# A change to a kernel

A Trainium2 kernel in Tile for eight cores. Each change is traced through the code before it is run; then its result is given, and at the end why.

## The inputs

From the reference program:

~~~python
kernel_name = 'mk_seq_postln_d1_jaxref_r4_9d5e8f'
~~~

The reference program's inputs, by name, type and shape, before any split over the cores:

~~~text
L0_attn_hidden_states: bfloat16 [1, 2048, 512]
L0_attn_Wq: bfloat16 [512, 2048]
L0_attn_bq: bfloat16 [2048]
L0_attn_Wcmp: bfloat16 [512, 1]
L0_attn_bcmp: bfloat16 [1]
L0_attn_Wk: bfloat16 [512, 128]
L0_attn_bk: bfloat16 [128]
L0_attn_Wv: bfloat16 [512, 128]
L0_attn_bv: bfloat16 [128]
L0_attn_Wlk: bfloat16 [512, 2048]
L0_attn_blk: bfloat16 [2048]
L0_attn_Wlv: bfloat16 [512, 2048]
L0_attn_blv: bfloat16 [2048]
L0_attn_qn_w: bfloat16 [128]
L0_attn_kn_w: bfloat16 [128]
L0_attn_Wo: bfloat16 [2048, 512]
L0_attn_bo: bfloat16 [512]
L0_ffn_gate_w: bfloat16 [16, 512]
L0_ffn_expert_bias: bfloat16 [16]
L0_ffn_w1: bfloat16 [16, 512, 352]
L0_ffn_w2: bfloat16 [16, 352, 512]
L0_ffn_w3: bfloat16 [16, 512, 352]
L0_ffn_sw1: bfloat16 [512, 704]
L0_ffn_sw2: bfloat16 [704, 512]
L0_ffn_sw3: bfloat16 [512, 704]
~~~

## The kernel

This version passes the check below.

~~~python
from concourse import mybir
import concourse.bass as bass
import numpy as np
import ml_dtypes
A = mybir.AluOpType
ACT = mybir.ActivationFunctionType
X = mybir.AxisListType.X
BF = mybir.dt.bfloat16
F = mybir.dt.float32
ALL = ("core_a", "core_b", "hbm")
RG = [list(range(8))]
NEG = -1e30
NT = 16
NA = 14
def input_shard_spec():
    col = (None, ALL)
    return {
        "L0_attn_Wq": col,
        "L0_attn_Wlk": col,
        "L0_attn_Wlv": col,
        "L0_attn_bq": (ALL,),
        "L0_attn_blk": (ALL,),
        "L0_attn_blv": (ALL,),
    }
def _tables():
    half = 32
    inv = 1.0 / 10000.0 ** (np.arange(half, dtype=np.float32) * np.float32(2.0 / 64))
    inv = inv.astype(np.float32)
    def cs(pos):
        ang = pos.astype(np.float32)[..., None] * inv
        c, s = np.cos(ang), np.sin(ang)
        cc = np.concatenate([c, c], -1)
        ss = np.concatenate([-s, s], -1)
        return cc, ss
    p = np.arange(128)[:, None]
    cc, ss = cs(np.arange(NT)[None, :] * 128 + p)
    ce, se = cs((np.arange(4)[None, :] * 128 + p + 1) * 4 - 1)
    return cc, ss, ce, se
def kernel(tc, ins, outs):
    nc = tc.nc
    out = outs[0][:]
    bf = ml_dtypes.bfloat16
    g = {k[3:]: v[:] for k, v in ins.items()}
    x = g["attn_hidden_states"][0]
    def inline(a, name):
        return nc.inline_tensor(np.ascontiguousarray(a), name=name)
    ccn, ssn, cen, sen = _tables()
    q_ = np.arange(128)[:, None]
    k_ = np.arange(128)[None, :]
    mprev = np.where(k_ >= q_, 0.0, NEG)
    mcur = np.where(k_ <= q_, 0.0, NEG)
    cmask = np.where(np.arange(32)[None, :] * 4 + 3 <= q_, 0.0, NEG)
    bmask = (q_ // 4 == np.arange(32)[None, :]).astype(np.float32)
    e0 = np.zeros((128, 128)); e0[0] = 1.0
    ident = np.eye(128)
    cb = np.concatenate([ident, 0.5 * ident, e0, mprev, mcur, cmask, bmask], 1).astype(bf)
    cb_d = inline(cb, "cb")
    tabd = inline(np.stack([ccn, ssn], 2).astype(np.float32), "tab")
    tabed = inline(np.stack([cen, sen], 2).astype(np.float32), "tabe")
    idf_d = inline(np.eye(128, dtype=np.float32), "idf")
    pid = nc.sync.partition_id()
    tt, ts = nc.vector.tensor_tensor, nc.vector.tensor_scalar
    def collective(o, i, **kw):
        with tc.collective(replica_groups=RG, shared_outs=[o], sems=1) as cc:
            (r,) = cc.sems
            n = cc.remote_dma_broadcast_einops(o, i, remote_sem=r, **kw)
            cc.wait_inc(r, n, acquire=[o])
    with (
        tc.sbuf_pool(name="keep", bufs=1) as K,
        tc.sbuf_pool(name="kwk", bufs=2) as KW,
        tc.tile_pool(name="dr", bufs=1, space=bass.MemoryType.DRAM) as DR,
        tc.psum_pool(name="ps", bufs=1) as PS,
    ):
        def pR(shape, dt=F):
            return PS.tile(shape, dt, tag="R", bufs=3, name="pR")
        def pS(shape, dt=F):
            return PS.tile(shape, dt, tag="S", bufs=2, name="pS")
        def pQ(shape, dt=F):
            return PS.tile(shape, dt, tag="Q", bufs=2, name="pQ")
        def pL(shape, dt=F):
            return PS.tile(shape, dt, tag="L", bufs=1, name="pL")
        cbt = K.tile([128, cb.shape[1]], BF, name="cbt")
        ide, idh, e0t = cbt[:, 0:128], cbt[:, 128:256], cbt[:, 256:384]
        mloc, cmk, bmk = cbt[:, 384:640], cbt[:, 640:672], cbt[:, 672:704]
        idf = K.tile([128, 128], F, name="idf")
        mhalf = K.tile([128, 8], F, name="mhalf")
        wo = K.tile([128, 16, 512], BF, name="wo")
        w1a = K.tile([128, 4, 2816], BF, name="w1a")
        w3a = K.tile([128, 4, 2816], BF, name="w3a")
        w2a = K.tile([128, NA, 512], BF, name="w2a")
        s1 = K.tile([128, 4, 704], BF, name="s1")
        s3 = K.tile([128, 4, 704], BF, name="s3")
        s2 = K.tile([128, 6, 512], BF, name="s2")
        rctx = [K.tile([128, 8, 256], BF, name=f"rctx{r}") for r in range(2)]
        xres = K.tile([128, 2, 512], BF, name="xres")
        bot = K.tile([128, 512], BF, name="bot")
        gw = K.tile([16, 512], BF, name="gw")
        gwT = K.tile([128, 4, 16], F, name="gwT")
        eb = K.tile([128, 16], BF, name="eb")
        x1, x1T, cwb = [], [], []
        def post_tiles(P, r):
            x1.append(P.tile([128, 512], F, name=f"x1_{r}"))
            x1T.append(P.tile([128, 4, 128], BF, name=f"x1T{r}"))
            cwb.append(P.tile([128, 16, 128], BF, name=f"cwb{r}"))
        post_tiles(K, 0)
        cwd = [DR.tile([16, 128], BF, name=f"cwd{r}") for r in range(2)]
        w2v = g["ffn_w2"].rearrange("e h d -> (e h) d").rearrange("(k p) d -> p k d", p=128)
        def layernorm(o, s):
            st6 = KW.tile([128, 6], F, tag="st6", name="st6")
            mv = KW.tile([128, 2], F, tag="mv", name="mv")
            rs = KW.tile([128, 1], F, tag="rs", name="rs")
            nc.vector.bn_stats(out=st6[:], in_=s)
            nc.vector.bn_aggr(out=mv[:], in_=st6[:])
            ts(out=rs[:], in0=mv[:, 1:2], scalar1=1e-5, scalar2=None, op0=A.add)
            nc.gpsimd.tensor_tensor(out=rs[:], in0=rs[:], in1=mhalf[:, 0:1], op=A.pow)
            ts(out=o, in0=s, scalar1=mv[:, 0:1], scalar2=rs[:], op0=A.subtract, op1=A.mult)
        def post(r):
            p = pR([128, 512]) if r else pQ([128, 512])
            for R_ in range(8):
                for h in range(2):
                    nc.tensor.matmul(p[:], lhsT=rctx[r][:, R_, 128 * h:128 * h + 128], rhs=wo[:, 2 * R_ + h], start=(R_ == 0 and h == 0), stop=False)
                if R_ % 2:
                    yield
            nc.tensor.matmul(p[:], lhsT=e0t, rhs=bot[:], start=False, stop=True)
            sres = KW.tile([128, 512], F, tag="sres", bufs=1, name="sres")
            tt(out=sres[:], in0=p[:], in1=xres[:, r], op=A.add)
            layernorm(x1[r][:], sres[:])
            yield
            pt = pR([128, 4, 128])
            for k in range(4):
                nc.tensor.transpose(pt[:, k], x1[r][:, 128 * k:128 * k + 128], idf[:])
            x1Tf = KW.tile([128, 4, 128], F, tag="x1Tf", bufs=1, name="x1Tf")
            nc.scalar.copy(out=x1T[r][:], in_=pt[:])
            nc.vector.tensor_copy(out=x1Tf[:], in_=pt[:])
            yield
            pg = pR([128, 16])
            for k in range(4):
                nc.tensor.matmul(pg[:], lhsT=x1Tf[:, k], rhs=gwT[:, k], start=(k == 0), stop=(k == 3))
            sc = KW.tile([128, 16], F, tag="sc", name="sc")
            ts(out=sc[:], in0=pg[:], scalar1=-80.0, scalar2=-1.0, op0=A.max, op1=A.mult)
            nc.scalar.activation(out=sc[:], in_=sc[:], func=ACT.Exp)
            ts(out=sc[:], in0=sc[:], scalar1=1.0, scalar2=None, op0=A.add)
            nc.vector.reciprocal(out=sc[:], in_=sc[:])
            sb = KW.tile([128, 16], F, tag="sb", name="sb")
            tt(out=sb[:], in0=sc[:], in1=eb[:], op=A.add)
            gp = KW.tile([128, 8], F, tag="gp", name="gp")
            nc.vector.memset(gp[:], NEG)
            nc.vector.reduce_max(out=gp[:, 0:4], in_=sb[:].rearrange("p (a b) -> p a b", b=4), axis=X)
            t8 = KW.tile([128, 8], F, tag="t8", name="t8")
            nc.vector.max(out=t8[:], in_=gp[:])
            gm = KW.tile([128, 4], F, tag="gm", name="gm")
            ts(out=gm[:], in0=gp[:, 0:4], scalar1=t8[:, 1:2], scalar2=None, op0=A.is_ge)
            ts(out=gm[:], in0=gm[:], scalar1=1e30, scalar2=NEG, op0=A.mult, op1=A.add)
            sb4 = sb[:].rearrange("p (a b) -> p a b", b=4)
            tt(out=sb4, in0=sb4, in1=gm[:].unsqueeze(2).to_broadcast([128, 4, 4]), op=A.add)
            t82 = KW.tile([128, 8], F, tag="t82", name="t82")
            nc.vector.max(out=t82[:], in_=sb[:])
            den = KW.tile([128, 1], F, tag="den", name="den")
            cw = KW.tile([128, 16], F, tag="cw", name="cw")
            nc.vector.scalar_tensor_tensor(out=cw[:], in0=sb[:], scalar=t82[:, 3:4], in1=sc[:], op0=A.is_ge, op1=A.mult, accum_out=den[:])
            nc.vector.reciprocal(out=den[:], in_=den[:])
            ts(out=cw[:], in0=cw[:], scalar1=den[:], scalar2=None, op0=A.mult)
            yield
            pcw = pR([16, 128])
            nc.tensor.transpose(pcw[:], cw[:], idf[:])
            cwT = KW.tile([16, 128], BF, tag="cwT", name="cwT")
            nc.vector.tensor_copy(out=cwT[:], in_=pcw[:])
            nc.sync.dma_start(out=cwd[r][:], in_=cwT[:])
            nc.sync.dma_start(out=cwb[r][:], in_=cwd[r][:].partition_broadcast(128))
        with (
            tc.sbuf_pool(name="att", bufs=1) as T,
            tc.sbuf_pool(name="wk", bufs=2) as W,
        ):
            wqkv = T.tile([128, 4, 768], BF, name="wqkv")
            wkv = T.tile([128, 4, 256], BF, name="wkv")
            wc = T.tile([128, 4, 1], BF, name="wc")
            brow = T.tile([128, 768 + 256], BF, name="brow")
            wn = T.tile([128, 2, 128], BF, name="wn")
            wn2 = T.tile([128, 2, 2, 64], F, name="wn2")
            ckT = T.tile([128, 512], BF, name="ckT")
            cv = T.tile([128, 4, 128], BF, name="cv")
            ctxT = [T.tile([128, 8, 256], BF, name=f"ctxT{r}") for r in range(2)]
            psp_bufs = [T.tile([128, 2, 512], BF, name=f"psp{i}") for i in range(2)]
            xv = x.rearrange("(t p) d -> p t d", p=128)
            xn, tabs, ft = [None] * 4, [None] * 4, [None] * NT
            def load_chunk(c):
                s4 = slice(4 * c, 4 * c + 4)
                xn[c] = W.tile([128, 4, 512], BF, tag="xn", bufs=2, name="xn")
                nc.sync.dma_start(out=xn[c][:], in_=xv[:, s4])
            def load_tab(c):
                tabs[c] = W.tile([128, 4, 2, 64], F, tag="tab", bufs=2, name="tab")
                nc.sync.dma_start(out=tabs[c][:], in_=tabd[:][:, 4 * c:4 * c + 4])
            nc.vector.memset(mhalf[:], -0.5)
            nc.gpsimd.memset(brow[:], 0.0)
            nc.scalar.dma_start(out=cbt[:], in_=cb_d[:])
            load_chunk(0)
            nc.scalar.dma_start(out=wc[:], in_=g["attn_Wcmp"].rearrange("(k p) o -> p k o", p=128))
            nc.scalar.dma_start(out=idf[:], in_=idf_d[:])
            for i, (n, w) in enumerate((("bq", "Wq"), ("blk", "Wlk"), ("blv", "Wlv"))):
                nc.sync.dma_start(out=wqkv[:, :, 256 * i:256 * i + 256], in_=g["attn_" + w].rearrange("(k p) d -> p k d", p=128))
            nc.scalar.dma_start(out=wn[:, 0], in_=g["attn_qn_w"].partition_broadcast(128))
            nc.scalar.dma_start(out=wn[:, 1], in_=g["attn_kn_w"].partition_broadcast(128))
            for i, n in enumerate(("bq", "blk", "blv")):
                nc.scalar.dma_start(out=brow[0:1, 256 * i:256 * i + 256], in_=g["attn_" + n].unsqueeze(0))
            load_tab(0)
            for i, n in enumerate(("k", "v")):
                nc.sync.dma_start(out=wkv[:, :, 128 * i:128 * i + 128], in_=g["attn_W" + n].rearrange("(k p) d -> p k d", p=128))
            for i, n in enumerate(("k", "v")):
                nc.sync.dma_start(out=brow[0:1, 768 + 128 * i:768 + 128 * i + 128], in_=g["attn_b" + n].unsqueeze(0))
            tabe = T.tile([128, 4, 2, 64], F, name="tabe")
            nc.sync.dma_start(out=tabe[:], in_=tabed[:])
            load_chunk(1)
            load_tab(1)
            nc.gpsimd.memset(bot[:], 0.0)
            for i in range(2):
                nc.gpsimd.tensor_copy(out=wn2[:, i, 0], in_=wn[:, i, 0:64])
                nc.gpsimd.tensor_copy(out=wn2[:, i, 1, 0:32], in_=wn[:, i, 32:64])
                nc.gpsimd.tensor_copy(out=wn2[:, i, 1, 32:64], in_=wn[:, i, 0:32])
            def fold(t):
                c, tl = t // 4, t % 4
                ft[t] = W.tile([128, 2, 2, 64], F, tag="ft", bufs=3, name="ft")
                nc.gpsimd.tensor_tensor(out=ft[t][:], in0=tabs[c][:, tl].unsqueeze(1).to_broadcast([128, 2, 2, 64]), in1=wn2[:], op=A.mult)
            xT = [None] * 4
            def load_late(i):
                if i == 0:
                    nc.sync.dma_start(out=bot[0:1, :], in_=g["attn_bo"].unsqueeze(0))
                    nc.sync.dma_start(out=eb[:], in_=g["ffn_expert_bias"].partition_broadcast(128))
                    nc.sync.dma_start(out=gw[:], in_=g["ffn_gate_w"])
                    nc.sync.dma_start(out=wo[:], in_=g["attn_Wo"].rearrange("(k p) d -> p k d", p=128))
                    nc.sync.dma_start(out=xres[:, 0], in_=x[bass.ds(pid * 128, 128), :])
                    nc.sync.dma_start(out=xres[:, 1], in_=x[bass.ds(pid * 128 + 1024, 128), :])
                elif i == 1:
                    nc.sync.dma_start(out=s1[:], in_=g["ffn_sw1"].rearrange("(k p) h -> p k h", p=128))
                    nc.sync.dma_start(out=s3[:], in_=g["ffn_sw3"].rearrange("(k p) h -> p k h", p=128))
                    nc.sync.dma_start(out=s2[:, 0:5], in_=g["ffn_sw2"][0:640].rearrange("(k p) d -> p k d", p=128))
                    nc.sync.dma_start(out=s2[0:64, 5], in_=g["ffn_sw2"][640:704])
                    for e in range(8):
                        for d, s in ((w1a, "ffn_w1"), (w3a, "ffn_w3")):
                            nc.sync.dma_start(out=d[:, :, 352 * e:352 * e + 352], in_=g[s][e].rearrange("(k p) h -> p k h", p=128))
                    nc.sync.dma_start(out=w2a[:], in_=w2v[:, 0:NA])
            def chunk(c):
                xT[c] = W.tile([128, 4, 512], BF, tag="xT", bufs=2, name="xT")
                for t2 in range(2):
                    p = pR([128, 4, 256], BF)
                    for i in range(2):
                        for k in range(4):
                            nc.tensor.transpose(p[:, k, 128 * i:128 * i + 128], xn[c][:, 2 * t2 + i, 128 * k:128 * k + 128], ide)
                    if t2 == 0 or c == 0:
                        nc.vector.tensor_copy(out=xT[c][:, :, 256 * t2:256 * t2 + 256], in_=p[:])
                    else:
                        nc.scalar.copy(out=xT[c][:, :, 256:512], in_=p[:])
                    if t2 == 0:
                        yield
            def compress(c):
                pl = pR([128, 4])
                for t in range(4):
                    for k in range(4):
                        nc.tensor.matmul(pl[:, t:t + 1], lhsT=xT[c][:, k, 128 * t:128 * t + 128], rhs=wc[:, k, :], start=(k == 0), stop=(k == 3))
                L = W.tile([128, 4], F, tag="L", name="L")
                nc.vector.tensor_copy(out=L[:], in_=pl[:])
                yield
                plt = pR([4, 128])
                nc.tensor.transpose(plt[:], L[:], idf[:])
                LT = W.tile([4, 32, 4], F, tag="LT", name="LT")
                mg = W.tile([4, 32], F, tag="mg", name="mg")
                v = plt[:].rearrange("p (a b) -> p a b", b=4)
                nc.vector.reduce_max(out=mg[:], in_=v, axis=X)
                tt(out=LT[:], in0=v, in1=mg[:].unsqueeze(2).to_broadcast([4, 32, 4]), op=A.subtract)
                nc.scalar.activation(out=LT[:], in_=LT[:], func=ACT.Exp)
                yield
                nc.vector.reduce_sum(out=mg[:], in_=LT[:], axis=X)
                nc.vector.reciprocal(out=mg[:], in_=mg[:])
                tt(out=LT[:], in0=LT[:], in1=mg[:].unsqueeze(2).to_broadcast([4, 32, 4]), op=A.mult)
                yield
                pw = pR([128, 4])
                nc.tensor.transpose(pw[:], LT[:].rearrange("p a b -> p (a b)"), idf[0:4, 0:4])
                wt = W.tile([128, 4], F, tag="wt", name="wt")
                nc.vector.tensor_copy(out=wt[:], in_=pw[:])
                Ws = W.tile([128, 4, 32], BF, tag="Ws", name="Ws")
                tt(out=Ws[:], in0=bmk.unsqueeze(1).to_broadcast([128, 4, 32]), in1=wt[:].unsqueeze(2).to_broadcast([128, 4, 32]), op=A.mult)
                yield
                pe = pR([128, 4, 128])
                for k in range(4):
                    for t in range(4):
                        nc.tensor.matmul(pe[:, k, 32 * t:32 * t + 32], lhsT=xn[c][:, t, 128 * k:128 * k + 128], rhs=Ws[:, t, :], start=True, stop=True)
                ET = W.tile([128, 4, 128], BF, tag="ET", name="ET")
                nc.scalar.copy(out=ET[:], in_=pe[:])
                yield
                p = pR([128, 256])
                for k in range(4):
                    nc.tensor.matmul(p[:], lhsT=ET[:, k], rhs=wkv[:, k, :], start=(k == 0), stop=False)
                nc.tensor.matmul(p[:], lhsT=e0t, rhs=brow[:, 768:1024], start=False, stop=True)
                sE = W.tile([128, 1], F, tag="sE", name="sE")
                j = W.tile([128, 128], BF, tag="junk", name="junk")
                nc.scalar.activation(out=j[:], in_=p[:, 0:128], func=ACT.Square, accum_out=sE[:])
                AE = W.tile([128, 64], F, tag="AE", name="AE")
                BE = W.tile([128, 64], F, tag="BE", name="BE")
                AEb = W.tile([128, 128], BF, tag="AEb", name="AEb")
                if c == 0:
                    tt(out=tabe[:], in0=tabe[:], in1=wn2[:, 1].unsqueeze(1).to_broadcast([128, 4, 2, 64]), op=A.mult)
                tt(out=AE[:], in0=p[:, 0:64], in1=tabe[:, c, 0], op=A.mult)
                tt(out=BE[:, 0:32], in0=p[:, 32:64], in1=tabe[:, c, 1, 0:32], op=A.mult)
                tt(out=BE[:, 32:64], in0=p[:, 0:32], in1=tabe[:, c, 1, 32:64], op=A.mult)
                tt(out=AEb[:, 0:64], in0=AE[:], in1=BE[:], op=A.add)
                tt(out=AEb[:, 64:128], in0=p[:, 64:128], in1=wn[:, 1, 64:128], op=A.mult)
                nc.scalar.copy(out=cv[:, c], in_=p[:, 128:256])
                ts(out=sE[:], in0=sE[:], scalar1=1.0 / 128, scalar2=1e-6, op0=A.mult, op1=A.add)
                nc.gpsimd.tensor_tensor(out=sE[:], in0=sE[:], in1=mhalf[:, 0:1], op=A.pow)
                yield
                dgE = W.tile([128, 128], BF, tag="dgE", name="dgE")
                ts(out=dgE[:], in0=ide, scalar1=sE[:], scalar2=None, op0=A.mult)
                yield
                p2 = pR([128, 128])
                nc.tensor.matmul(p2[:], lhsT=AEb[:], rhs=dgE[:], start=True, stop=True)
                nc.scalar.copy(out=ckT[:, 128 * c:128 * c + 128], in_=p2[:])
            def gate_t():
                p = pR([128, 4, 16], BF)
                for k in range(4):
                    nc.tensor.transpose(p[:, k], gw[:, 128 * k:128 * k + 128], cbt[0:16, 0:16])
                nc.vector.tensor_copy(out=gwT[:], in_=p[:])
                yield
            qk = [None] * NT
            vv = [None] * NT
            st_ = {}
            def prepA(t):
                c, tl = t // 4, t % 4
                tk = slice(128 * tl, 128 * tl + 128)
                pq = pQ([128, 4, 128])
                for k in range(4):
                    nc.tensor.matmul(pq[:], lhsT=xT[c][:, k, tk], rhs=wqkv[:, k, 0:512], start=(k == 0), stop=False)
                nc.tensor.matmul(pq[:], lhsT=e0t, rhs=brow[:, 0:512], start=False, stop=True)
                pv = pR([128, 2, 128])
                for k in range(4):
                    nc.tensor.matmul(pv[:], lhsT=xT[c][:, k, tk], rhs=wqkv[:, k, 512:768], start=(k == 0), stop=False)
                nc.tensor.matmul(pv[:], lhsT=e0t, rhs=brow[:, 512:768], start=False, stop=True)
                st_["A", t] = (pq, pv)
            def square(t):
                pq, pv = st_["A", t]
                ss = W.tile([128, 4], F, tag="ss", bufs=2, name="ss")
                for i in range(4):
                    j = W.tile([128, 128], BF, tag="junk", name="junk")
                    nc.scalar.activation(out=j[:], in_=pq[:, i], func=ACT.Square, accum_out=ss[:, i:i + 1])
                vv[t] = W.tile([128, 2, 128], BF, tag="vv", bufs=7, name="vv")
                nc.scalar.copy(out=vv[t][:], in_=pv[:])
                st_["Q", t] = ss
            def rinv(t):
                ss = st_.pop(("Q", t))
                ts(out=ss[:, 0:2], in0=ss[:, 0:2], scalar1=128e-6, scalar2=None, op0=A.add)
                ts(out=ss[:, 2:4], in0=ss[:, 2:4], scalar1=1.0 / 128, scalar2=1e-6, op0=A.mult, op1=A.add)
                rr = W.tile([128, 4], F, tag="rr", name="rr")
                nc.gpsimd.tensor_tensor(out=rr[:], in0=ss[:], in1=mhalf[:, 0:4], op=A.pow)
                dg = W.tile([128, 4, 128], BF, tag="dg", bufs=3, name="dg")
                nc.gpsimd.tensor_tensor(out=dg[:], in0=ide.unsqueeze(1).to_broadcast([128, 4, 128]), in1=rr[:].unsqueeze(2).to_broadcast([128, 4, 128]), op=A.mult)
                st_["D", t] = dg
            def rope(t):
                pq, _ = st_.pop(("A", t))
                Aq = W.tile([128, 4, 64], F, tag="Aq", name="Aq")
                Bq = W.tile([128, 4, 64], F, tag="Bq", name="Bq")
                Ab = W.tile([128, 4, 128], BF, tag="Ab", bufs=3, name="Ab")
                P4 = pq[:].rearrange("p (a b) d -> p a b d", a=2)
                Cs, Ss = ft[t][:, :, 0], ft[t][:, :, 1]
                B4 = Bq[:].rearrange("p (a b) d -> p a b d", a=2)
                A4 = Aq[:].rearrange("p (a b) d -> p a b d", a=2)
                Ab4 = Ab[:].rearrange("p (a b) d -> p a b d", a=2)
                tt(out=A4, in0=P4[:, :, :, 0:64], in1=Cs.unsqueeze(2).to_broadcast([128, 2, 2, 64]), op=A.mult)
                tt(out=B4[:, :, :, 0:32], in0=P4[:, :, :, 32:64], in1=Ss[:, :, 0:32].unsqueeze(2).to_broadcast([128, 2, 2, 32]), op=A.mult)
                tt(out=B4[:, :, :, 32:64], in0=P4[:, :, :, 0:32], in1=Ss[:, :, 32:64].unsqueeze(2).to_broadcast([128, 2, 2, 32]), op=A.mult)
                tt(out=Ab4[:, :, :, 64:128], in0=P4[:, :, :, 64:128], in1=wn[:, :, 64:128].unsqueeze(2).to_broadcast([128, 2, 2, 64]), op=A.mult)
                nc.gpsimd.tensor_tensor(out=Ab[:, :, 0:64], in0=Aq[:], in1=Bq[:], op=A.add)
                st_["B", t] = Ab
            def prepB(t):
                Ab, dg = st_.pop(("B", t)), st_.pop(("D", t))
                pt = pR([128, 4, 128])
                for i in range(4):
                    nc.tensor.matmul(pt[:, i], lhsT=Ab[:, i], rhs=dg[:, i], start=True, stop=True)
                qk[t] = W.tile([128, 4, 128], BF, tag="qk", bufs=4, name="qk")
                nc.scalar.copy(out=qk[t][:], in_=pt[:])
            def score(t):
                Wd = 32 * (t + 1)
                lo = 0 if t > 0 else 1
                st = W.tile([128, 4], F, tag="st", bufs=3, name="st")
                psl = pL([128, 2, 256])
                for h in range(2):
                    nc.tensor.matmul(psl[:, h, 128 * lo:256], lhsT=ide, rhs=mloc[:, 128 * lo:256], start=True, stop=False)
                    if t > 0:
                        nc.tensor.matmul(psl[:, h, 0:128], lhsT=qk[t][:, h], rhs=qk[t - 1][:, 2 + h], start=False, stop=False)
                    nc.tensor.matmul(psl[:, h, 128:256], lhsT=qk[t][:, h], rhs=qk[t][:, 2 + h], start=False, stop=True)
                nml = W.tile([128, 2], F, tag="nml", name="nml")
                nc.vector.reduce_max(out=nml[:], in_=psl[:, :, 128 * lo:256], axis=X, negate=True)
                if Wd <= 256:
                    ps_ = pS([128, 2, 256])
                    pss = [ps_[:, h, 0:Wd] for h in range(2)]
                else:
                    pss = [pS([128, 512])[:, 0:Wd] for h in range(2)]
                for h in range(2):
                    nc.tensor.matmul(pss[h], lhsT=qk[t][:, h], rhs=ckT[:, 0:Wd], start=True, stop=False)
                    nc.tensor.matmul(pss[h][:, Wd - 32:Wd], lhsT=ide, rhs=cmk, start=False, stop=True)
                Pl = W.tile([128, 2, 256], BF, tag="Pl", name="Pl")
                for h in range(2):
                    nc.scalar.activation(out=Pl[:, h, 128 * lo:256], in_=psl[:, h, 128 * lo:256], func=ACT.Exp, bias=nml[:, h:h + 1], accum_out=st[:, h:h + 1])
                tv = W.tile([128, 2, 8], F, tag="tv", name="tv")
                nms = W.tile([128, 2], F, tag="nms", name="nms")
                for h in range(2):
                    nc.vector.max(out=tv[:, h], in_=pss[h])
                ts(out=nms[:], in0=tv[:, :, 0], scalar1=-1e29, scalar2=-1.0, op0=A.max, op1=A.mult)
                es = W.tile([128, 2, 512], BF, tag="es", name="es")
                st_["S", t] = (st, pss, tv, nms, es, Pl)
            def exps(t):
                st, pss, tv, nms, es, Pl = st_["S", t]
                Wd = 32 * (t + 1)
                for h in range(2):
                    nc.scalar.activation(out=es[:, h, 0:Wd], in_=pss[h], func=ACT.Exp, bias=nms[:, h:h + 1])
            def select(t):
                st, pss, tv, nms, es, Pl = st_.pop(("S", t))
                Wd = 32 * (t + 1)
                Ps = psp_bufs[t % 2]
                for h in range(2):
                    nc.vector.scalar_tensor_tensor(out=Ps[:, h, 0:Wd], in0=pss[h], scalar=tv[:, h, 7:8], in1=es[:, h, 0:Wd], op0=A.is_ge, op1=A.mult, accum_out=st[:, 2 + h:3 + h])
                ts(out=st[:], in0=st[:], scalar1=1e-9, scalar2=None, op0=A.max)
                rc = W.tile([128, 4], F, tag="rc", name="rc")
                nc.vector.reciprocal(out=rc[:], in_=st[:])
                dg = W.tile([128, 4, 128], BF, tag="dga", name="dga")
                nc.gpsimd.tensor_tensor(out=dg[:], in0=idh.unsqueeze(1).to_broadcast([128, 4, 128]), in1=rc[:].unsqueeze(2).to_broadcast([128, 4, 128]), op=A.mult)
                st_["P", t] = (Pl, Ps, dg)
            def trans(t):
                Pl, Ps, dg = st_.pop(("P", t))
                nb = (32 * (t + 1) + 127) // 128
                lo = 0 if t > 0 else 1
                ptl = pR([128, 2, 2, 128])
                for h in range(2):
                    for b in range(lo, 2):
                        nc.tensor.matmul(ptl[:, h, b], lhsT=Pl[:, h, 128 * b:128 * b + 128], rhs=dg[:, h], start=True, stop=True)
                PTl = W.tile([128, 2, 2, 128], BF, tag="PTl", name="PTl")
                nc.scalar.copy(out=PTl[:, :, lo:2], in_=ptl[:, :, lo:2])
                PTs = W.tile([128, 2, 4, 128], BF, tag="PTs", name="PTs")
                if nb <= 2:
                    p_ = pR([128, 2, 2, 128])
                    pts = [p_[:, 0], p_[:, 1]]
                else:
                    pts = [pR([128, 4, 128]) for h in range(2)]
                for h in range(2):
                    for b in range(nb):
                        nc.tensor.matmul(pts[h][:, b], lhsT=Ps[:, h, 128 * b:128 * b + 128], rhs=dg[:, 2 + h], start=True, stop=True)
                if nb <= 2:
                    nc.vector.tensor_copy(out=PTs[:, :, 0:nb], in_=p_[:, :, 0:nb])
                else:
                    nc.vector.tensor_copy(out=PTs[:, 0, 0:nb], in_=pts[0][:, 0:nb])
                    nc.scalar.copy(out=PTs[:, 1, 0:nb], in_=pts[1][:, 0:nb])
                st_["T", t] = (PTl, PTs)
            def pv_(t):
                PTl, PTs = st_.pop(("T", t))
                nb = (32 * (t + 1) + 127) // 128
                lo = 0 if t > 0 else 1
                pc = pR([128, 2, 128])
                for h in range(2):
                    ops = [(vv[t - 1 + b][:, h], PTl[:, h, b]) for b in range(lo, 2)]
                    ops += [(cv[:, b], PTs[:, h, b]) for b in range(nb)]
                    for i, (l, r) in enumerate(ops):
                        nc.tensor.matmul(pc[:, h], lhsT=l, rhs=r, start=(i == 0), stop=(i == len(ops) - 1))
                nc.scalar.copy(out=ctxT[t // 8][:, t % 8], in_=pc[:].rearrange("p a b -> p (a b)"))
            starts = {-4: [lambda: compress(0)], 9: [gate_t], 11: [lambda: post(0)]}
            for c in range(1, 4):
                starts.setdefault(4 * c - 7, []).append(lambda c=c: chunk(c))
                starts.setdefault(4 * c - 6, []).append(lambda c=c: compress(c))
            active = []
            def side():
                for a_ in list(active):
                    if next(a_, StopIteration) is StopIteration:
                        active.remove(a_)
            def ok(t):
                return 0 <= t < NT
            with tc.manual_schedule(engines={mybir.EngineType.PE, mybir.EngineType.Activation, mybir.EngineType.DVE, mybir.EngineType.Pool}):
                for _ in chunk(0):
                    pass
                for s in range(-4, NT + 1):
                    active += [f() for f in starts.get(s, [])]
                    if s in (0, 4):
                        load_tab(s // 4 + 2)
                        load_late(s // 4)
                    if s in (-1, 3):
                        load_chunk(s // 4 + 3)
                    if s == -4:
                        for b in psp_bufs:
                            nc.gpsimd.memset(b[:], 0.0)
                    if s == 9:
                        collective(rctx[0][:], ctxT[0][:], rearrange="R P S F -> S P R F")
                    if ok(s + 3):
                        square(s + 3)
                    if s < 0:
                        side()
                    if ok(s + 1):
                        score(s + 1)
                    if ok(s + 3):
                        rinv(s + 3)
                    if ok(s - 1):
                        pv_(s - 1)
                    if ok(s + 1):
                        exps(s + 1)
                    if ok(s):
                        trans(s)
                    side()
                    if ok(s + 2):
                        prepB(s + 2)
                    if ok(s + 3):
                        rope(s + 3)
                    if ok(s + 1):
                        select(s + 1)
                    side()
                    if ok(s + 4):
                        prepA(s + 4)
                        fold(s + 4)
                while active:
                    side()
                collective(rctx[1][:], ctxT[1][:], rearrange="R P S F -> S P R F")
        with (
            tc.sbuf_pool(name="ffn", bufs=1) as T,
            tc.sbuf_pool(name="fwk", bufs=2) as W,
        ):
            post_tiles(T, 1)
            w2b = T.tile([128, 44 - NA, 512], BF, name="w2b")
            w1b = T.tile([128, 4, 2816], BF, name="w1b")
            w3b = T.tile([128, 4, 2816], BF, name="w3b")
            og = [wo[:, 8 * r:8 * r + 8, :] for r in range(2)]
            yo = [T.tile([128, 512], BF, name=f"yo{r}") for r in range(2)]
            def lw2(a, b):
                nc.sync.dma_start(out=w2b[:, a - NA:b - NA], in_=w2v[:, a:b])
            lw2(14, 18)
            lw2(18, 22)
            for e in range(8):
                for d, s in ((w1b, "ffn_w1"), (w3b, "ffn_w3")):
                    nc.sync.dma_start(out=d[:, :, 352 * e:352 * e + 352], in_=g[s][8 + e].rearrange("(k p) h -> p k h", p=128))
                if e % 2 == 0:
                    a = 22 + 11 * e // 4
                    b = 22 + 11 * (e + 2) // 4
                    lw2(a, b)
            tiles = [("s", j, 64 if j == 5 else 128) for j in range(6)] + [("e", j, 128) for j in range(44)]
            batches = [tiles[0:4], tiles[4:6]] + [tiles[6 + 4 * i:10 + 4 * i] for i in range(11)]
            def cw_regions(j0, n):
                res = []
                for j in range(j0, j0 + n):
                    a = 128 * j
                    while a < 128 * j + 128:
                        e = a // 352
                        b = min(352 * (e + 1), 128 * j + 128)
                        if a == 128 * j and b == a + 128 and res and res[-1][2] == e and res[-1][1] == (0, 128) and res[-1][0][1] == j - j0:
                            res[-1][0][1] += 1
                        else:
                            lo_, hi_ = a - 128 * j, b - 128 * j
                            for c0_, c1_ in ([(32, 64), (64, 128)] if lo_ == 32 else [(lo_, hi_)]):
                                res.append(([j - j0, j - j0 + 1], (c0_, c1_), e))
                        a = b
                return res
            def ffn(r, hook):
                py = pL([128, 512])
                pend = None
                def second(bt, hh, first, last):
                    for i, (kd, j, m) in enumerate(bt):
                        w = s2[0:m, j] if kd == "s" else (w2a[:, j] if j < NA else w2b[:, j - NA])
                        nc.tensor.matmul(py[:], lhsT=hh[0:m, i], rhs=w, start=(first and i == 0), stop=(last and i == len(bt) - 1))
                for bi, bt in enumerate(batches):
                    n = len(bt)
                    pa, pb = pS([128, 4, 128]), pQ([128, 4, 128])
                    for i, (kd, j, m) in enumerate(bt):
                        wa, wb, off = (s1, s3, 0) if kd == "s" else (w1a, w3a, 0) if j < 22 else (w1b, w3b, 22)
                        c0 = 128 * (j - off)
                        for w, pp in ((wa, pa), (wb, pb)):
                            for k in range(4):
                                nc.tensor.matmul(pp[0:m, i], lhsT=w[:, k, c0:c0 + m], rhs=x1T[r][:, k], start=(k == 0), stop=(k == 3))
                    sa = W.tile([128, 4, 128], BF, tag="sa", name="sa")
                    hh = W.tile([128, 4, 128], BF, tag="hh", bufs=3, name="hh")
                    regs = [(slice(0, 128), slice(0, n))] if bt[-1][2] == 128 else [(slice(0, 128), slice(0, n - 1)), (slice(0, 64), slice(n - 1, n))]
                    for a, b in regs:
                        nc.scalar.activation(out=sa[a, b], in_=pa[a, b], func=ACT.Silu)
                        tt(out=hh[a, b], in0=pb[a, b], in1=sa[a, b], op=A.mult)
                    if bt[0][0] == "e":
                        for (ta, tb), (pa_, pb_), e in cw_regions(bt[0][1], n):
                            v = hh[pa_:pb_, ta:tb]
                            tt(out=v, in0=v, in1=cwb[r][pa_:pb_, e].unsqueeze(1).to_broadcast([pb_ - pa_, tb - ta, 128]), op=A.mult)
                    if pend is not None:
                        second(*pend, first=(bi == 1), last=False)
                    pend = (bt, hh)
                    if hook is not None and bi >= 2:
                        next(hook, None)
                second(*pend, first=False, last=True)
                s = KW.tile([128, 512], F, tag="sres", bufs=1, name="sres")
                tt(out=s[:], in0=py[:], in1=x1[r][:], op=A.add)
                layernorm(yo[r][:], s[:])
            def store(r):
                collective(og[r], yo[r][:], repeat="R P F -> S P R F")
                nc.sync.dma_start(out=out[0, 1024 * r:1024 * r + 1024].rearrange("(c p) d -> p c d", p=128), in_=og[r])
            hook = post(1)
            ffn(0, hook)
            for _ in hook:
                pass
            store(0)
            ffn(1, None)
            store(1)
~~~

## The check

Each version is built for the chip and then run in the instruction-level simulator with its race detector on. The run must end, and the outputs must be finite and agree with the reference within bounds. A version can fail by a data race, a semaphore race, a deadlock, NaN or inf, wrong values, a read of memory that it has not written, or a refusal by the build. The simulator fills memory that was never written with NaN and refuses most reads of bytes that still belong to an earlier tile. Tile gives a tile its slot at its first write; tiles of one tag take their slots in the order in which the code first writes them, while other ready work may be reordered; a deadlock over slots is found when the kernel is built.

## Change 1, to the kernel above

~~~diff
--- before.py
+++ after.py
@@ -329,7 +329,7 @@
                 for k in range(4):
                     nc.tensor.matmul(pq[:], lhsT=xT[c][:, k, tk], rhs=wqkv[:, k, 0:512], start=(k == 0), stop=False)
                 nc.tensor.matmul(pq[:], lhsT=e0t, rhs=brow[:, 0:512], start=False, stop=True)
-                pv = pR([128, 2, 128])
+                pv = pL([128, 2, 128])
                 for k in range(4):
                     nc.tensor.matmul(pv[:], lhsT=xT[c][:, k, tk], rhs=wqkv[:, k, 512:768], start=(k == 0), stop=False)
                 nc.tensor.matmul(pv[:], lhsT=e0t, rhs=brow[:, 512:768], start=False, stop=True)
@@ -430,17 +430,23 @@
                 for h in range(2):
                     for b in range(lo, 2):
                         nc.tensor.matmul(ptl[:, h, b], lhsT=Pl[:, h, 128 * b:128 * b + 128], rhs=dg[:, h], start=True, stop=True)
-                PTl = W.tile([128, 2, 2, 128], BF, tag="PTl", name="PTl")
-                nc.scalar.copy(out=PTl[:, :, lo:2], in_=ptl[:, :, lo:2])
-                PTs = W.tile([128, 2, 4, 128], BF, tag="PTs", name="PTs")
                 if nb <= 2:
                     p_ = pR([128, 2, 2, 128])
                     pts = [p_[:, 0], p_[:, 1]]
                 else:
+                    p_ = None
                     pts = [pR([128, 4, 128]) for h in range(2)]
                 for h in range(2):
                     for b in range(nb):
                         nc.tensor.matmul(pts[h][:, b], lhsT=Ps[:, h, 128 * b:128 * b + 128], rhs=dg[:, 2 + h], start=True, stop=True)
+                st_["C", t] = (ptl, p_, pts)
+            def tcopy(t):
+                ptl, p_, pts = st_.pop(("C", t))
+                nb = (32 * (t + 1) + 127) // 128
+                lo = 0 if t > 0 else 1
+                PTl = W.tile([128, 2, 2, 128], BF, tag="PTl", name="PTl")
+                PTs = W.tile([128, 2, 4, 128], BF, tag="PTs", name="PTs")
+                nc.scalar.copy(out=PTl[:, :, lo:2], in_=ptl[:, :, lo:2])
                 if nb <= 2:
                     nc.vector.tensor_copy(out=PTs[:, :, 0:nb], in_=p_[:, :, 0:nb])
                 else:
@@ -458,7 +464,7 @@
                     for i, (l, r) in enumerate(ops):
                         nc.tensor.matmul(pc[:, h], lhsT=l, rhs=r, start=(i == 0), stop=(i == len(ops) - 1))
                 nc.scalar.copy(out=ctxT[t // 8][:, t % 8], in_=pc[:].rearrange("p a b -> p (a b)"))
-            starts = {-4: [lambda: compress(0)], 9: [gate_t], 11: [lambda: post(0)]}
+            starts = {-4: [lambda: compress(0)], 9: [gate_t], 12: [lambda: post(0)]}
             for c in range(1, 4):
                 starts.setdefault(4 * c - 7, []).append(lambda c=c: chunk(c))
                 starts.setdefault(4 * c - 6, []).append(lambda c=c: compress(c))
@@ -484,31 +490,32 @@
                             nc.gpsimd.memset(b[:], 0.0)
                     if s == 9:
                         collective(rctx[0][:], ctxT[0][:], rearrange="R P S F -> S P R F")
-                    if ok(s + 3):
-                        square(s + 3)
-                    if s < 0:
+                    if s < 0 or s > 11:
                         side()
-                    if ok(s + 1):
-                        score(s + 1)
                     if ok(s + 3):
                         rinv(s + 3)
                     if ok(s - 1):
+                        tcopy(s - 1)
+                    if ok(s + 1):
+                        score(s + 1)
+                    if ok(s + 2):
+                        prepB(s + 2)
+                    if ok(s + 1):
+                        exps(s + 1)
+                    if ok(s + 3):
+                        rope(s + 3)
+                    side()
+                    if ok(s + 4):
+                        fold(s + 4)
+                        prepA(s + 4)
+                        square(s + 4)
+                    side()
+                    if ok(s - 1):
                         pv_(s - 1)
                     if ok(s + 1):
-                        exps(s + 1)
+                        select(s + 1)
                     if ok(s):
                         trans(s)
-                    side()
-                    if ok(s + 2):
-                        prepB(s + 2)
-                    if ok(s + 3):
-                        rope(s + 3)
-                    if ok(s + 1):
-                        select(s + 1)
-                    side()
-                    if ok(s + 4):
-                        prepA(s + 4)
-                        fold(s + 4)
                 while active:
                     side()
                 collective(rctx[1][:], ctxT[1][:], rearrange="R P S F -> S P R F")
~~~

### Trace

1. The diff, hunk by hunk.
 - `prepA`: `pv` moves from tag R (3 banks) to tag L (1 bank), which `score` uses for `psl`.
 - `trans`: it now only does matmuls and leaves `(ptl, p_, pts)` in `st_["C", t]`. The new `tcopy(t)` pops this, allocates `PTl` and `PTs`, and copies. The R tiles therefore stay live from `trans` to `tcopy`.
 - `starts`: `post(0)` starts at 12 instead of 11.
 - Loop: the first `side()` runs for `s < 0 or s > 11`. The order becomes rinv(s+3), tcopy(s-1), score(s+1), prepB(s+2), exps(s+1), rope(s+3), side, fold/prepA/square(s+4), side, pv_(s-1), select(s+1), trans(s).

2. Tag L, one bank. Could `pv` and `psl` block each other? At step s, `psl` is written in `score(s+1)` and last read there by `nc.scalar.activation(out=Pl[:, h, ...`. Then `prepA(s+4)` writes `pv`, and `square(s+4)` immediately after reads it with `nc.scalar.copy(out=vv[t][:], in_=pv[:])`. The next `psl` comes in step s+1. Every release precedes the next first write in code order, so the tag closes. `py` in `ffn` comes later.

3. Names and first trips. At s=-4, prepA(0) and square(0) run. At s=-3, `rinv(0)` pops ("Q",0) and rope(0) pops ("A",0). At s=-2, prepB(0) pops "B" and "D". At s=-1, score(0) reads `qk[0]`, then exps and select(0) run. At s=0, trans(0) pops "P". At s=1, tcopy(0) and pv_(0) run. Each key is set before its pop. For `nb <= 2`, `p_` is a tile; otherwise it is None and `pts` is used. `tcopy` recomputes the same `nb` and `lo`, and the slices it copies are the slices the matmuls wrote.

4. `ckT` and `cv` timing. `compress` has seven yields, so eight calls. For c=0, started at -4, the sides number 3, 3, then 2 of step -2, so it ends before score(0) at -1. For c=1, started at -2: 3, 3, then 2 at step 0, before score(4) at 3. For c=2, started at 2 with two per step, it ends at step 5, before score(8) at 7. For c=3, started at 6, it ends at step 9, before score(12) at 11. `chunk(3)` starts at 5 and ends that step, before prepA(12) at 8. These are in time.

5. SBUF slots.
 - `dga` (2): select(s+1) writes while dg(s) awaits trans(s). Two are live, and select(s+2) reuses dg(s) after trans(s).
 - `Pl` (2): Pl(s+2) in step s+1 reuses Pl(s) after trans(s).
 - `psp_bufs[t % 2]`: select(s+1) and trans(s) use opposite parities.
 - `PTl`/`PTs` (2): written in tcopy, read by pv_ in the same step.
 - `ss` (2): square(s+4) to rinv in the next step.
 - `qk` (4): prepB(s+2) while qk[s+1] is live.
 None of these overfills.

6. The collective at s=9 reads `ctxT[0]`, t=0..7. pv_(7) runs in step 8, ahead of it. pv_(15) runs in step 16, ahead of the final collective. Both reads follow their writers.

7. Tag Q, two banks. At step 12 the first side runs post(0)'s `pQ([128, 512])` while pq(15) waits for rope(15) later in step 12. pq(14) went at rope(14) in step 11. The live set is pq(15) plus `p`, exactly two. prepA ends at s=11, so no third request appears.

8. Tag R, three banks. What does trans(s) leave live across the step boundary? For t≤7, `nb <= 2`: `ptl` and `p_`, two banks. For t≥8, nb is 3 or 4: `ptl` and two `pts`, all three banks. They are freed by tcopy(t): ACT reads `ptl` and `pts[1]`, DVE reads `pts[0]`. Anything that first writes an R tile between trans(s) and tcopy(s) meets a full tag. Through step 11 no R request lies between them: step s+1 does only DMAs, the collective and rinv before tcopy. From step 12 on, a `side()` lies there.

9. What does that first side run? Only post(0) is active then: compress(3) ended in step 9 and gate_t also finished in step 9. The calls of post(0), three per step, are:
 - Step 12: calls 1, 2, 3 are R_=0-1, 2-3, 4-5.
 - Step 13, first side: call 4 is R_=6-7, with no R tile. Second side: call 5 is the e0t matmul and layernorm. Third side: call 6 is `pt = pR([128, 4, 128])`, copied out by ACT and DVE within the call. Here trans(12) was already copied by tcopy(12), so this one fits.
 - Step 13 then runs pv_(12) (`pc`, copied at once), select(14) and trans(13). For t=13, nb=(448+127)//128=4, so `ptl`, `pts[0]`, `pts[1]` fill all three R banks.
 - Step 14, first side: call 7 begins `pg = pR([128, 16])` and writes it with four PE matmuls. tcopy(13) comes after this side.

10. Does anything let the copies of tcopy(13) go first? Call 7 puts on DVE `ts(out=sc[:], in0=pg[:], ...`, which needs `pg`, and on ACT `nc.scalar.activation(out=sc[:], in_=sc[:], func=ACT.Exp)`, which needs that DVE result. tcopy(13) comes behind both: on ACT the `PTl` copy and the `pts[1]` copy follow the Exp; on DVE the `pts[0]` copy follows the whole routing chain. The loop is inside `tc.manual_schedule(engines={PE, Activation, DVE, Pool})`, whose name and set point to code order on exactly these queues; its implementation is not printed. The Trainium skill's PSUM page says the ScalarE and VectorE queues are strict FIFO, so once queued in that order no copy can overtake.
 The cycle is: `pg` matmul waits for an R bank, the bank waits for a copy in tcopy(13), the copy waits behind Exp or `ts`, and these wait for `pg`. All three banks close in the same loop, so whichever slot is chosen, the result is the same.

11. Remaining: call 8, `pcw = pR([16, 128])`, falls in step 14's second side, after tcopy(13), and fits. Steps 15 and 16 have no active generator in the first side. In pv_, `pc` is requested after tcopy of the same t, and fits. No new operand is illegal: `pv` still goes through PSUM to ACT, and Pool touches no PSUM.

12. Weighing: the names, the data flow and the other tags hold. The one fault is tag R at step 14: four tiles are needed in three banks, with every release behind the consumer of the fourth. If the four queues keep code order, it is certain and independent of timing, and slot deadlocks are found at build. The remaining doubt is whether the scheduler could hoist the ready copies. The forecast is a deadlock over PSUM slots between `pg` of post(0) and the tiles of trans(13).

Verdict before the run: it deadlocks (chance of passing: 6 in 100).

### Result

The version deadlocked.

~~~text
concourse.bass_interp.DeadlockException: Deadlock detected!
Tile pR_2245 (needed by I-2246, InstMatmult from kernel.py::138) is waiting for a slot of tag 'R' of pool 'ps' (bufs=3); all of that tag's slots are held by pR_2230, pR_2235, pR_2236.
Tile pQ_2511 (needed by I-2516, InstMatmult from kernel.py::575) is waiting for a slot of tag 'Q' of pool 'ps' (bufs=2); all of that tag's slots are held by pQ_2445, pQ_2483.
If the tiles on a line above must be live at the same time, raise bufs= for their tag or give some of them another tag.
Core 0, ins I-2247, InstMatmult from kernel.py::138 deadlocked waiting for instruction I-2246, InstMatmult from kernel.py::138 to start in instruction I-2247
Core 0, ins I-2248, InstMatmult from kernel.py::138 deadlocked waiting for instruction I-2247, InstMatmult from kernel.py::138 to start in instruction I-2248
Core 0, ins I-2251, InstTensorScalarPtr from kernel.py::140 deadlocked waiting for instruction I-2249, InstMatmult from kernel.py::138 to complete in instruction I-2251
Core 0, ins I-2252, InstActivation from kernel.py::141 deadlocked waiting for instruction I-2251, InstTensorScalarPtr from kernel.py::140 to complete in instruction I-2252
Core 0, ins I-2253, InstTensorScalarPtr from kernel.py::142 deadlocked waiting for instruction I-2252, InstActivation from kernel.py::141 to complete in instruction I-2253
Core 0, ins I-2253, InstTensorScalarPtr from kernel.py::142 deadlocked waiting for instruction I-2251, InstTensorScalarPtr from kernel.py::140 to start in instruction I-2253
Core 0, ins I-2254, InstReciprocal from kernel.py::143 deadlocked waiting for instruction I-2253, InstTensorScalarPtr from kernel.py::142 to complete in instruction I-2254
Core 0, ins I-2256, InstTensorTensor from kernel.py::145 deadlocked waiting for instruction I-2254, InstReciprocal from kernel.py::143 to complete in instruction I-2256
Core 0, ins I-2258, InstMemset from kernel.py::1
~~~

## Trying a fix

Steps 9 and 10 found it: pR_2245, needed by I-2246, is `pg`; pR_2230, pR_2235 and pR_2236 are `ptl` and both `pts`; kernel.py::140 and ::141 are `ts` and Exp. The pQ_2511 line is likely follow-on. The message is cut. The extra side must follow `tcopy`.

~~~diff
--- before.py
+++ after.py
@@ -491,10 +491,10 @@
                     if s == 9:
                         collective(rctx[0][:], ctxT[0][:], rearrange="R P S F -> S P R F")
-                    if s < 0 or s > 11:
-                        side()
                     if ok(s + 3):
                         rinv(s + 3)
                     if ok(s - 1):
                         tcopy(s - 1)
+                    if s < 0 or s > 11:
+                        side()
                     if ok(s + 1):
                         score(s + 1)
~~~

At step 14 `tcopy(13)` now frees all three R banks before call 7 writes `pg`. Every other R tile of a side call is read within that call. Side counts per step stay, so `ckT`, `cv` and `xT` keep their deadlines. Tag Q still peaks at two in step 12: pq(15) and the `p` of post(0). For negative s only `rinv` moves ahead, and it shares no slot with `compress`. A hidden fault in the remaining new order is the main risk, and a small one. Chance of passing: 91 in 100.

The patched version passed the check.

The run confirms that the R cycle is gone and no other fault shows; the patched version was not run on a chip. The patch cures the fault, but gives up the side work before `tcopy`, and before `rinv` for negative `s` too. "The extra side must follow `tcopy`" is too strong: `s in (12, 13)` in place of `s > 11` also keeps `pg` behind `tcopy(13)`. The try guessed at the pQ_2511 line's origin.

## Why change 1 failed

The deciding rule comes from the code and the message: with order kept per engine, the releases of a full tag must not stand behind consumers of a tile for which that tag has no slot left.

Before the change, `trans` copied `ptl` and its `pts` out itself, so every R tile had its release in code order before any `side()` could request another.

On a chip. The build stops while the instructions are being ordered, so no program exists and nothing reaches a chip.

The trace in hindsight. The forecast of the trace was right. Steps 8 to 10 decided it, and their counts hold: four yields in the `R_` loop, then layernorm as call 5, `pt` as call 6 and `pg` as call 7; nb=(448+127)//128=4.

Step 10 rested on the unprinted implementation of `tc.manual_schedule`. The result settles the doubt in step 12: the ready copies were not hoisted past the consumers of `pg`. The trace named no second fault, and the patched version showed none.

To carry over. When a change splits PSUM producers from their evacuating copies across a loop step under a fixed engine order, list every tile of that tag requested in between, counting generator calls step by step, and check that no copy stands behind a consumer of one tile too many.
